# A change to a kernel

A Trainium2 kernel in Tile for eight cores. Each change is traced through the code before it is run; then its result is given, and at the end why.

## The inputs

From the reference program:

~~~python
kernel_name = 'mk_seq_preln_d1_jaxref_r4_cc7249'
~~~

The reference program's inputs, by name, type and shape, before any split over the cores:

~~~text
L0_attn_x: bfloat16 [16, 512, 256]
L0_attn_Wq: bfloat16 [256, 256]
L0_attn_bq: bfloat16 [256]
L0_attn_Wk: bfloat16 [256, 256]
L0_attn_bk: bfloat16 [256]
L0_attn_Wv: bfloat16 [256, 256]
L0_attn_bv: bfloat16 [256]
L0_attn_Wo: bfloat16 [256, 256]
L0_ffn_router_w: bfloat16 [8, 256]
L0_ffn_router_b: bfloat16 [8]
L0_ffn_temperature: bfloat16 [1]
L0_ffn_wg: bfloat16 [8, 256, 512]
L0_ffn_wp: bfloat16 [8, 256, 512]
L0_ffn_wo: bfloat16 [8, 512, 256]
~~~

## The kernel

This version passes the check below.

~~~python
from concourse import bass, mybir
from concourse.masks import make_identity
from concourse.libnrt import PhysicalAddress, get_dma_mask_from_physical, logical_to_physical_core_id
FP = mybir.dt.float32
BF = mybir.dt.bfloat16
U32 = mybir.dt.uint32
A = mybir.ActivationFunctionType
O = mybir.AluOpType
X = mybir.AxisListType.X
CAP = 168
ROWS = 192
def input_shard_spec():
    return {"L0_attn_x": (("core_a", "core_b", "hbm"), None, None)}
def kernel(tc, ins, outs):
    nc = tc.nc
    v, s, g_, pe = nc.vector, nc.scalar, nc.gpsimd, nc.tensor
    x = ins["L0_attn_x"]
    out = outs[0]
    ALL = [list(range(8))]
    with tc.sbuf_pool(name="const", bufs=1) as cp, tc.sbuf_pool(name="work", bufs=2) as wp_, \
            tc.psum_pool(name="pm", bufs=2) as pm:
        ES = {mybir.EngineType.PE, mybir.EngineType.Activation, mybir.EngineType.DVE}
        ordered = tc.manual_schedule(engines=ES | {mybir.EngineType.Pool})
        ordered.__enter__()
        early = tc.manual_schedule(engines={mybir.EngineType.SP})
        early.__enter__()
        xs = cp.tile([128, 8, 256], BF, name="xs")
        wn = {}
        for nm in ("k", "q"):
            wn[nm] = cp.tile([128, 2, 256], BF, name="wn" + nm)
        def ldx(eng, c0, n):
            b = c0 // 4
            eng.dma_start(out=xs[:, c0:c0 + n, :], in_=x[b].rearrange("(c p) e -> p c e", p=128)[:, c0 - 4 * b:c0 - 4 * b + n, :])
        def ldw(eng, t, nm):
            eng.dma_start(out=t[:], in_=ins[nm][:, :].rearrange("(c p) e -> p c e", p=128))
        ldx(nc.sync, 0, 2)
        ldx(s, 2, 2)
        ldw(nc.sync, wn["q"], "L0_attn_Wq")
        ldw(s, wn["k"], "L0_attn_Wk")
        wv_n = cp.tile([128, 2, 256], BF, name="wvn")
        bqk = cp.tile([4, 2, 4, 32], BF, name="bqk")
        bv = cp.tile([128, 256], BF, name="bv")
        ident = cp.tile([128, 128], BF, name="ident")
        make_identity(nc, ident[:])
        halfc = cp.tile([128, 4], FP, name="halfc")
        g_.memset(halfc[:], -0.5)
        v.memset(bqk[:], 0.0)
        for k, nm in enumerate(("q", "k")):
            nc.sync.dma_start(out=bqk[:, k, :, 0:16], in_=ins["L0_attn_b" + nm][:].rearrange("(g i d) -> g i d", g=4, i=4))
        ldw(nc.sync, wv_n, "L0_attn_Wv")
        warm = cp.tile([128, 4], FP, name="warm")
        s.activation(warm[:], halfc[:], A.Exp)
        nc.sync.dma_start(out=bv[:], in_=ins["L0_attn_bv"][:].partition_broadcast(128))
        ldx(nc.sync, 4, 4)
        wo_n = cp.tile([128, 2, 256], BF, name="won")
        nc.sync.dma_start(out=wo_n[:], in_=ins["L0_attn_Wo"][:, :].rearrange("(c p) e -> p c e", p=128))
        rb = cp.tile([128, 8], BF, name="rb")
        nc.sync.dma_start(out=rb[:], in_=ins["L0_ffn_router_b"][:].partition_broadcast(128))
        tmp = cp.tile([128, 1], BF, name="tmp")
        nc.sync.dma_start(out=tmp[:], in_=ins["L0_ffn_temperature"][:].partition_broadcast(128))
        rw_n = cp.tile([8, 256], BF, name="rwn")
        nc.sync.dma_start(out=rw_n[:], in_=ins["L0_ffn_router_w"][:, :])
        xrT = []
        for b in range(2):
            t = cp.tile([128, 2, 512], BF, name=f"xrT{b}")
            nc.sync.dma_start_transpose(out=t[:], in_=x[b])
            xrT.append(t)
        wg = cp.tile([128, 8, 2, 512], BF, name="wg")
        wpp = cp.tile([128, 8, 2, 512], BF, name="wpp")
        wo = cp.tile([128, 8, 4, 256], BF, name="wo")
        for e in range(8):
            nc.sync.dma_start(out=wg[:, e], in_=ins["L0_ffn_wg"][e].rearrange("(c p) f -> p c f", p=128))
            nc.sync.dma_start(out=wpp[:, e], in_=ins["L0_ffn_wp"][e].rearrange("(c p) f -> p c f", p=128))
            nc.sync.dma_start(out=wo[:, e], in_=ins["L0_ffn_wo"][e].rearrange("(c p) f -> p c f", p=128))
        ohs = [[cp.tile([128, 4, 2, ROWS], BF, name=f"oh{b}{k}") for k in range(4)] for b in range(2)]
        hs = [cp.tile([128, 4, ROWS], BF, name=f"h{k}") for k in range(4)]
        ind = cp.tile([128, 4], FP, name="ind")
        sel4 = ident[:].rearrange("p (a b) -> p a b", a=4)
        augq = cp.tile([128, 512], BF, name="augq")
        augk = cp.tile([128, 512], BF, name="augk")
        v.memset(augq[:], 0.0)
        wT = {}
        for nm in ("k", "q"):
            wT[nm] = cp.tile([128, 2, 16, 32], BF, name="wT" + nm)
            v.memset(wT[nm][:, :, :, 16:32], 0.0)
        for r in (16, 17, 18):
            v.tensor_reduce(ind[:, r - 16:r - 15], sel4[:, :, r], X, O.add)
        v.tensor_scalar(augk[:], augq[:], ind[:, 2:3], None, O.add)
        v.tensor_copy(augq[:, 0:1], ind[:, 0:1])
        v.tensor_copy(augq[:, 511:512], ind[:, 1:2])
        v.tensor_scalar(augk[:, 511:512], ind[:, 0:1], -4.0e9, ind[:, 2:3], O.mult, O.add)
        v.tensor_scalar(augk[:, 0:1], ind[:, 1:2], -4.0e9, ind[:, 2:3], O.mult, O.add)
        aug = {"q": augq, "k": augk}
        bqkf = {nm: cp.tile([128, 4], FP, name=f"bf{nm}") for nm in ("q", "k")}
        identf = cp.tile([128, 128], FP, name="identf")
        ones = cp.tile([128, 128], FP, name="ones")
        onesb = cp.tile([128, 128], BF, name="onesb")
        io8i = cp.tile([128, 8], mybir.dt.int32, name="io8i")
        io8 = cp.tile([128, 8], FP, name="io8")
        base8 = cp.tile([128, 8], FP, name="base8")
        triu = cp.tile([128, 128], BF, name="triu")
        ioci = cp.tile([128, CAP], mybir.dt.int32, name="ioci")
        ioc = cp.tile([128, CAP], BF, name="ioc")
        def late_consts():
            for b in range(2):
                g_.memset(vA[b][:, :, :, 16:32], 1.0)
            g_.memset(onesb[:], 1.0)
            g_.tensor_copy(identf[:], ident[:])
            g_.memset(ones[:], 1.0)
            g_.iota(io8i[:], pattern=[[1, 8]], base=0, channel_multiplier=0)
            g_.tensor_copy(io8[:], io8i[:])
            g_.tensor_scalar(base8[:], io8[:], float(ROWS), None, O.mult)
            g_.memset(triu[:], 1.0)
            g_.affine_select(out=triu[:], in_=triu[:], pattern=[[1, 128]], base=0, channel_multiplier=-1, compare_op=O.is_gt, fill=0.0)
            g_.iota(ioci[:], pattern=[[1, CAP]], base=0, channel_multiplier=0)
            g_.tensor_copy(ioc[:], ioci[:])
            for b in range(2):
                for o in ohs[b]:
                    g_.memset(o[:, :, :, CAP:ROWS], 0.0)
            for h in hs:
                g_.memset(h[:, :, CAP:ROWS], 0.0)
        invT = cp.tile([128, 1], FP, name="invT")
        sumrw = cp.tile([128, 8], FP, name="sumrw")
        rwT = cp.tile([128, 2, 8], BF, name="rwT")
        woT = cp.tile([128, 2, 272], BF, name="woT")
        wvT = cp.tile([128, 2, 256], BF, name="wvT")
        def mm(shape, dt=FP, nm="mm"):
            return pm.tile(list(shape), dt, name=nm, tag="mm")
        def prep_qk(nm, eng):
            pt = mm([128, 2, 256], BF)
            for c in range(2):
                for f in range(2):
                    pe.transpose(pt[:, c, 128 * f:128 * f + 128], wn[nm][:, f, 128 * c:128 * c + 128], ident[:])
            src = pt[:].rearrange("p c (h d) -> p c h d", h=16)
            (s.copy if eng is s else v.tensor_copy)(wT[nm][:, :, :, 0:16], src)
        def prep_v():
            pt = mm([128, 2, 256], BF)
            for c in range(2):
                for f in range(2):
                    pe.transpose(pt[:, c, 128 * f:128 * f + 128], wv_n[:, f, 128 * c:128 * c + 128], ident[:])
            v.tensor_copy(wvT[:], pt[:])
        def prep_o():
            pt = mm([128, 2, 256], BF)
            for c in range(2):
                for f in range(2):
                    pe.transpose(pt[:, c, 128 * f:128 * f + 128], wo_n[:, f, 128 * c:128 * c + 128], ident[:])
            v.tensor_copy(woT[:, :, 0:256], pt[:])
            ptr = mm([128, 2, 8], BF)
            for c in range(2):
                pe.transpose(ptr[:, c, :], rw_n[:, 128 * c:128 * c + 128], ident[0:8, 0:8])
            v.tensor_copy(rwT[:], ptr[:])
        def prep_r():
            pM = mm([128, 3, 8])
            for c in range(2):
                for f in range(2):
                    pe.matmul(pM[:, c, :], wo_n[:, f, 128 * c:128 * c + 128], rwT[:, f, :], start=f == 0, stop=f == 1)
            for f in range(2):
                pe.matmul(pM[:, 2, :], onesb[:], rwT[:, f, :], start=f == 0, stop=f == 1)
            mh = wp_.tile([128, 2, 8], FP, name="mh")
            v.tensor_copy(woT[:, :, 256:264], pM[:, 0:2, :])
            v.tensor_copy(mh[:], woT[:, :, 256:264])
            v.tensor_tensor(woT[:, :, 264:272], pM[:, 0:2, :], mh[:], O.subtract)
            v.tensor_copy(sumrw[:], pM[:, 2, :])
            v.tensor_scalar(invT[:], tmp[:], 0.1, None, O.max)
            v.reciprocal(invT[:], invT[:])
        def lnstats(src):
            st = wp_.tile([128, 4, 6], FP, name="st1")
            mv = wp_.tile([128, 4, 2], FP, name="mv1")
            rs = wp_.tile([128, 4], FP, name="rs1")
            for c in range(4):
                v.bn_stats(st[:, c, :], src[:, c, :])
                v.bn_aggr(mv[:, c, :], st[:, c, :])
            g_.tensor_scalar(rs[:], mv[:, :, 1], 1e-5, None, O.add)
            g_.tensor_tensor(rs[:], rs[:], halfc[:], O.pow)
            return mv, rs
        def lnapply(src, dst, mv, rs, eng):
            for c in range(4):
                eng.tensor_scalar(dst[:, c, :], src[:, c, :], mv[:, c, 0:1], rs[:, c:c + 1], O.subtract, O.mult)
        def tr_tok(src, dst, copy):
            pt = mm([128, 2, 512], BF)
            for e in range(2):
                for c in range(4):
                    pe.transpose(pt[:, e, 128 * c:128 * c + 128], src[:, c, 128 * e:128 * e + 128], ident[:])
            copy(dst[:], pt[:])
        ap_cm = tc.sbuf_pool(name="att", bufs=1)
        ap_ = ap_cm.__enter__()
        qT, kT, vA, xT1 = [], [], [], []
        for b in range(2):
            qT.append(ap_.tile([128, 4, 512], BF, name=f"qt{b}"))
            kT.append(ap_.tile([128, 4, 512], BF, name=f"kt{b}"))
            va = ap_.tile([128, 4, 16, 32], BF, name=f"va{b}")
            vA.append(va)
            xT1.append(ap_.tile([128, 2, 512], BF, name=f"xT{b}"))
        def ln1(b, eng):
            xn = ap_.tile([128, 4, 256], BF, name="xn", bufs=1)
            src = xs[:, 4 * b:4 * b + 4]
            lnapply(src, xn, *lnstats(src), eng)
            return xn
        def qk(b, gi, nm, cuts=(0, 512), dst=None, xT=None):
            dst = (qT[b] if nm == "q" else kT[b])[:, gi, :] if dst is None else dst[:]
            xT = xT or xT1[b]
            ps = mm([128, 512])
            for c in range(2):
                pe.matmul(ps[:], wT[nm][:, c, 4 * gi:4 * gi + 4, :].rearrange("p a b -> p (a b)"), xT[:, c, :], start=c == 0, stop=c == 1)
            for lo, hi in zip(cuts, cuts[1:]):
                v.scalar_tensor_tensor(dst[:, lo:hi], ps[:, lo:hi], bqkf[nm][:, gi:gi + 1], aug[nm][:, lo:hi], O.add, O.add)
        def vproj(b, t2, dst=None, xT=None):
            dst, xT = dst or vA[b], xT or xT1[b]
            ps = mm([128, 2, 256])
            for t in range(2):
                for c in range(2):
                    pe.matmul(ps[:, t, :], xT[:, c, 128 * (2 * t2 + t):128 * (2 * t2 + t) + 128], wvT[:, c, :], start=c == 0, stop=c == 1)
            v.tensor_tensor(dst[:, 2 * t2:2 * t2 + 2, :, 0:16], ps[:].rearrange("p t (h d) -> p t h d", h=16),
                            bv[:].rearrange("p (h d) -> p h d", h=16).unsqueeze(1).to_broadcast([128, 2, 16, 16]), O.add)
        mine = [cp.tile([128, 1024], BF, name=f"mine{b}") for b in range(2)]
        rcp = cp.tile([128, 2, 4, 2, 8], FP, name="rcp")
        attk = [cp.tile([128, 4, 256], BF, name=f"attk{b}") for b in range(2)]
        def scores(u, pr):
            b, gi, kc = u
            ps = psc.tile([128, 2, 512], FP, name="ps", tag="ps")
            for j in range(2):
                r = 32 * (2 * pr + j)
                pe.matmul(ps[:, j, :], kT[b][r:r + 32, gi, 128 * kc:128 * kc + 128], qT[b][r:r + 32, gi, :],
                          start=True, stop=True, tile_position=(r, 0))
            return ps
        def expo(ps):
            p = ap_.tile([128, 2, 512], BF, name="p", bufs=15)
            s.activation(p[:], ps[:], A.Exp, scale=0.25)
            return p
        po = [None]
        def pv(m, q, pts):
            b, gi, pr, j = m // 4, m % 4, q // 2, q % 2
            if not j:
                po[0] = mm([128, 4, 2, 32])
            o = po[0]
            for t in range(4):
                for k in range(4):
                    pe.matmul(o[:, t, j, :], pts[k][pr][:, j, 128 * t:128 * t + 128], vA[b][:, k, 4 * gi + 2 * pr + j, :],
                              start=k == 0, stop=k == 3)
            if j:
                rc = rcp[:, b, gi, pr, :].rearrange("p (t i) -> p t i", t=4)
                v.reciprocal(rc, o[:, :, :, 16])
                h = 4 * gi + 2 * pr
                v.tensor_tensor(attk[b][:, :, 16 * h:16 * h + 32].rearrange("p t (i d) -> p t i d", i=2), o[:, :, :, 0:16],
                                rc.unsqueeze(3).to_broadcast([128, 4, 2, 16]), O.mult)
        def wt(nm, shape=(128, 4, 8), dt=FP):
            return wp_.tile(list(shape), dt, name=nm)
        def b4(a):
            return a.unsqueeze(2).to_broadcast([128, 4, 8])
        def b8(a):
            return a.unsqueeze(1).to_broadcast([128, 4, 8])
        res = [None, None]
        state = [{}, {}]
        fl = cp.tile([128, 4], FP, name="fl")
        def after(b, tail):
            ev = v.tensor_copy
            def ev2(dst, src):
                s.copy(dst[:, 0], src[:, 0])
                v.tensor_copy(dst[:, 1], src[:, 1])
            st = state[b]
            def keep(key, make):
                if key not in st:
                    st[key] = make()
                return st[key]
            def s_att():
                st["aT"] = wp_.tile([128, 2, 512], BF, name="aT", bufs=1)
                tr_tok(attk[b], st["aT"], ev2 if tail else ev)
                keep("x1", lambda: wp_.tile([128, 4, 256], FP, name="x1"))
                keep("L", lambda: wt("L"))
                keep("st", lambda: wt("st", (128, 4, 6)))
                keep("mv", lambda: wt("mv", (128, 4, 2)))
                keep("rs", lambda: wt("rs", (128, 4)))
                keep("xn", lambda: wp_.tile([128, 4, 256], BF, name="xn2"))
            def s_wo(ts):
                def go():
                    for t in ts:
                        ps = (tm if tail else mm)([128, 272])
                        for c in range(2):
                            pe.matmul(ps[:], st["aT"][:, c, 128 * t:128 * t + 128], woT[:, c, :], start=c == 0, stop=False)
                        for c in range(2):
                            pe.matmul(ps[:, 256:264], xrT[b][:, c, 128 * t:128 * t + 128], rwT[:, c, :], start=False, stop=c == 1 and not tail)
                        if tail:
                            pe.matmul(ps[:, 0:256], ident[:], xs[:, 4 * b + t, :], start=False, stop=True)
                            s.copy(st["x1"][:, t, :], ps[:, 0:256])
                        else:
                            v.tensor_tensor(st["x1"][:, t, :], ps[:, 0:256], xs[:, 4 * b + t, :], O.add)
                        v.tensor_reduce(st["L"][:, t, :], ps[:, 256:272].rearrange("p (a e) -> p e a", a=2), X, O.add)
                        if tail:
                            v.bn_stats(st["st"][:, t, :], ps[:, 0:256])
                            v.bn_aggr(st["mv"][:, t, :], st["st"][:, t, :])
                    for t in () if tail else ts:
                        v.bn_stats(st["st"][:, t, :], st["x1"][:, t, :])
                        v.bn_aggr(st["mv"][:, t, :], st["st"][:, t, :])
                return go
            def s_ln():
                mv, rs, L = st["mv"], st["rs"], st["L"]
                g_.tensor_scalar(rs[:], mv[:, :, 1], 1e-5, None, O.add)
                g_.tensor_tensor(rs[:], rs[:], halfc[:], O.pow)
                t1 = wt("t1")
                v.tensor_tensor(t1[:], b4(mv[:, :, 0]), b8(sumrw[:]), O.mult)
                v.tensor_tensor(L[:], L[:], t1[:], O.subtract)
                v.tensor_tensor(L[:], L[:], b4(rs[:]), O.mult)
                v.tensor_tensor(L[:], L[:], b8(rb[:]), O.add)
                rm = wt("rm", (128, 4))
                v.tensor_reduce(rm[:], L[:], X, O.max)
                v.tensor_tensor(L[:], L[:], b4(rm[:]), O.subtract)
                lnapply(st["x1"], st["xn"], mv, rs, g_)
                g_.tensor_tensor(st["x1"][:], st["x1"][:], st["xn"][:], O.add)
            def s_c1():
                pt = mm([8, 4, 128])
                for t in range(4):
                    pe.transpose(pt[:, t, :], st["L"][:, t, :], identf[:])
                keep("cm", lambda: wt("cm", (8, 1)))
                v.tensor_reduce(st["cm"][:], pt[:].rearrange("p a b -> p (a b)"), X, O.max)
            def s_c2():
                pcm = mm([128, 8])
                pe.matmul(pcm[:], st["cm"][:].to_broadcast([8, 128]), identf[0:8, 0:8], start=True, stop=True)
                L = st["L"]
                v.tensor_tensor(L[:], L[:], b8(pcm[:]), O.subtract)
                keep("K", lambda: wt("K"))
            def s_c3():
                L = st["L"]
                s.activation(st["K"][:], L[:], A.Exp, scale=invT[:])
                keep("r", lambda: wt("rsk", (128, 4)))
                keep("c", lambda: wt("csk", (128, 8)))
                keep("G", lambda: wt("G"))
                keep("R", lambda: wt("R", dt=BF))
                v.tensor_reduce(st["r"][:], st["K"][:], X, O.add)
                v.reciprocal(st["r"][:], st["r"][:])
                v.tensor_tensor(st["R"][:], st["K"][:], b4(st["r"][:]), O.mult)
            def s_it(it):
                def go():
                    K, r, c, G = st["K"], st["r"], st["c"], st["G"]
                    pc = mm([128, 8])
                    for t in range(4):
                        pe.matmul(pc[:], onesb[:], st["R"][:, t, :], start=t == 0, stop=t == 3)
                    v.reciprocal(c[:], pc[:])
                    v.tensor_tensor(G[:], K[:], b8(c[:]), O.mult)
                    if it < 2:
                        v.tensor_reduce(r[:], G[:], X, O.add)
                        v.reciprocal(r[:], r[:])
                        v.tensor_tensor(st["R"][:], K[:], b4(r[:]), O.mult)
                    else:
                        s_m()
                return go
            def s_m():
                r, G = st["r"], st["G"]
                v.tensor_tensor(G[:], G[:], b4(r[:]), O.mult)
                m8 = keep("m8", lambda: wt("m8"))
                ix = wt("ix", dt=U32)
                for t in range(4):
                    v.max(m8[:, t, :], G[:, t, :])
                for t in range(4):
                    v.max_index(ix[:, t, :], m8[:, t, :], G[:, t, :])
                ixf = wt("ixf", (128, 4, 2))
                v.tensor_copy(ixf[:], ix[:, :, 0:2])
                o1 = keep("o1", lambda: wt("o1"))
                m = keep("m", lambda: wt("m", dt=BF))
                v.tensor_tensor(o1[:], b8(io8[:]), b4(ixf[:, :, 0]), O.is_equal)
                v.tensor_tensor(m[:], b8(io8[:]), b4(ixf[:, :, 1]), O.is_equal)
                v.tensor_tensor(m[:], o1[:], m[:], O.add)
                st["oh"] = ohs[b]
            def s_top():
                m = st["m"]
                pr = mm([128, 4, 8])
                pe.matmul(pr[:], triu[:], m[:], start=True, stop=False)
                for d in range(1, 4):
                    pe.matmul(pr[:, d:4, :], onesb[:], m[:, 0:4 - d, :], start=False, stop=d == 3)
                rk = keep("rk", lambda: wt("rk"))
                v.scalar_tensor_tensor(rk[:], pr[:], 1.0, m[:], O.add, O.mult)
                v.tensor_scalar(rk[:], rk[:], -1.0, None, O.add)
                v.tensor_reduce(fl[:, 1 + b:2 + b], rk[:].rearrange("p a b -> p (a b)"), X, O.max)
                if b:
                    v.tensor_scalar(fl[:, 1:3], fl[:, 1:3], float(CAP), None, O.is_ge)
            def gates_ops():
                G, m, m8 = st["G"], st["m"], st["m8"]
                q, gm = wt("q", (128, 4)), wt("gm")
                gk = keep("gk", lambda: wt("gk", (128, 4, 2)))
                gw = keep("gw", lambda: wt("gw", dt=BF))
                keep("idx", lambda: wt("idx", (128, 2, 4), U32))
                ov = keep("ov", lambda: wt("ov"))
                res[b] = (st["xn"], st["x1"], gw, st["oh"], st["idx"], gk)
                return [
                    lambda: v.tensor_reduce(q[:], G[:], X, O.add),
                    lambda: v.tensor_tensor(gm[:], G[:], m[:], O.mult),
                    lambda: v.tensor_scalar(q[:], q[:], 1e-8, 1e-8, O.add, O.mult),
                    lambda: v.tensor_scalar(ov[:], st["rk"][:], float(CAP), None, O.is_ge),
                    lambda: v.tensor_tensor(q[:], q[:], m8[:, :, 0], O.add),
                    lambda: v.tensor_tensor(q[:], q[:], m8[:, :, 1], O.add),
                    lambda: v.reciprocal(q[:], q[:]),
                    lambda: v.tensor_tensor(gk[:], m8[:, :, 0:2], q[:].unsqueeze(2).to_broadcast([128, 4, 2]), O.mult),
                    lambda: v.tensor_tensor(gw[:], gm[:], b4(q[:]), O.mult),
                ]
            def s_gates():
                for f in gates_ops():
                    f()
            st["gates_ops"] = gates_ops
            def rows_ops():
                pos, p1, rows = wt("pos"), wt("p1"), wt("rows", (128, 2, 4))
                rk, m, ov = st["rk"], st["m"], st["ov"]
                return [
                    lambda: v.tensor_tensor(pos[:], rk[:], b8(base8[:]), O.add),
                    lambda: v.scalar_tensor_tensor(pos[:], ov[:], 4096.0, pos[:], O.mult, O.add),
                    lambda: v.tensor_scalar(pos[:], pos[:], 4.0 * ROWS if b else 8.0 * ROWS, None, O.min),
                    lambda: v.tensor_tensor(p1[:], st["o1"][:], pos[:], O.mult),
                    lambda: v.tensor_tensor(pos[:], m[:], pos[:], O.mult),
                    lambda: v.tensor_reduce(rows[:, 0, :], p1[:], X, O.add),
                    lambda: v.tensor_reduce(rows[:, 1, :], pos[:], X, O.add),
                    lambda: v.tensor_tensor(rows[:, 1, :], rows[:, 1, :], rows[:, 0, :], O.subtract),
                    lambda: v.tensor_copy(st["idx"][:], rows[:]),
                ]
            def s_rows():
                for f in rows_ops():
                    f()
            st["rows_ops"] = rows_ops
            def oh_ops(k):
                return [lambda e=e, t=t: v.tensor_scalar(st["oh"][k][:, t, e, 0:CAP], ioc[:], st["rk"][:, t, 2 * k + e:2 * k + e + 1], None, O.is_equal)
                        for e in range(2) for t in range(4)]
            st["oh_ops"] = oh_ops
            def s_oh(k, v=v):
                def go():
                    for e in range(2):
                        for t in range(4):
                            v.tensor_scalar(st["oh"][k][:, t, e, 0:CAP], ioc[:], st["rk"][:, t, 2 * k + e:2 * k + e + 1], None, O.is_equal)
                return go
            wos = [s_wo(range(4))] if tail else [s_wo((0, 1)), s_wo((2, 3))]
            return [s_att] + wos + [s_ln, s_c1] + ([lambda: (s_c2(), s_c3())] if tail else [s_c2, s_c3]) + [s_it(i) for i in range(3)] + [s_top] + ([s_oh(0), s_gates, s_oh(3, g_), s_oh(1), s_oh(2)] if tail else
                    [s_oh(0), s_gates, s_oh(1, g_), s_oh(2, g_), s_oh(3)]) + [s_rows]
        tp_ = ptl = None
        def tm(shape, dt=FP):
            return ptl.tile(list(shape), dt, name="tm", tag="tm") if phase[0] else mm(shape, dt)
        phase = [0]
        def copy(dst, src):
            (s.copy if phase[0] else v.tensor_copy)(dst, src)
        yd = [nc.dram_tensor("yd0", [8 * ROWS + 1, 256], BF), nc.dram_tensor("yd1", [4 * ROWS + 1, 256], BF)]
        zrow = cp.tile([1, 256], BF, name="zrow")
        v.memset(zrow[:], 0.0)
        for b in range(2):
            nc.sync.dma_start(out=yd[b][(8 - 4 * b) * ROWS:(8 - 4 * b) * ROWS + 1, :], in_=zrow[:])
        class Sparse:
            def __init__(self, b):
                self.b = b
                self.xg, self.H, self.PO = {}, {}, {}
                self.xn, self.acc, self.gw, self.oh, self.idx, self.gk = res[b]
                self.ohf = [o[:].rearrange("p t e s -> p t (e s)") for o in self.oh]
            def gather(self, e):
                pgt = tm([128, 2, CAP])
                for d in range(2):
                    for t in range(4):
                        pe.matmul(pgt[:, d, :], self.xn[:, t, 128 * d:128 * d + 128], self.oh[e // 2][:, t, e % 2, 0:CAP], start=t == 0, stop=t == 3)
                xg = cp.tile([128, 2, CAP], BF, name="xg", bufs=6)
                self.xg[e] = xg
                return lambda: copy(xg[:], pgt[:])
            def weigh(self):
                self.ohg = [tp_.tile([128, 4, 2, ROWS], BF, name=f"ohg{k}") for k in (2, 3)]
                self.ohT = tp_.tile([128, 4, 6, 128], BF, name="ohT")
                for t in range(4):
                    for k in (2, 3):
                        g_.tensor_tensor(self.ohg[k - 2][:, t], self.oh[k][:, t], self.gw[:, t, 2 * k:2 * k + 2].unsqueeze(2).to_broadcast([128, 2, ROWS]), O.mult)
            def gp(self, e, f2):
                if not f2:
                    self.H[e] = hs[e % 4]
                if not phase[0]:
                    for f in (2 * f2, 2 * f2 + 1):
                        ps = mm([128, 2, CAP])
                        for k, w in enumerate((wg, wpp)):
                            for c in range(2):
                                pe.matmul(ps[:, k, :], w[:, e, c, 128 * f:128 * f + 128], self.xg[e][:, c, :], start=c == 0, stop=c == 1)
                        rg = cp.tile([128, 2, CAP], BF, name="rg", bufs=3)
                        v.tensor_scalar(rg[:, 0, :], ps[:, 0, :], 0.0, None, O.max)
                        v.tensor_tensor(self.H[e][:, f, 0:CAP], ps[:, 1, :], rg[:, 0, :], O.mult)
                    return None
                pg = tm([128, 2, CAP])
                pp = tm([128, 2, CAP])
                for w, dst in ((wg, pg), (wpp, pp)):
                    for f in range(2):
                        for c in range(2):
                            pe.matmul(dst[:, f, :], w[:, e, c, 128 * (2 * f2 + f):128 * (2 * f2 + f) + 128], self.xg[e][:, c, :], start=c == 0, stop=c == 1)
                def ev():
                    rg = cp.tile([128, 2, CAP], BF, name="rg", bufs=3)
                    s.activation(rg[:], pg[:], A.Relu)
                    v.tensor_tensor(self.H[e][:, 2 * f2:2 * f2 + 2, 0:CAP], pp[:], rg[:], O.mult)
                return ev
            def trans(self, t):
                pT = mm([128, 6, 128], BF)
                for T in range(6):
                    pe.transpose(pT[:, T, :], self.ohg[T // 3][:, t].rearrange("p e s -> p (e s)")[:, 128 * (T % 3):128 * (T % 3) + 128], ident[:])
                return lambda: s.copy(self.ohT[:, t], pT[:])
            def yy(self, ep):
                if not ep:
                    self.Y = (tp_ if self.b else cp).tile([128, 12, 256], BF, name=f"Y{self.b}")
                y0, y1, y2 = tm([128, 256]), tm([128, 256]), tm([128, 256])
                H0, H1 = self.H[2 * ep], self.H[2 * ep + 1]
                for f in range(4):
                    pe.matmul(y0[:], H0[:, f, 0:128], wo[:, 2 * ep, f, :], start=f == 0, stop=f == 3)
                for f in range(4):
                    pe.matmul(y1[0:64, :], H0[:, f, 128:192], wo[:, 2 * ep, f, :], start=f == 0, stop=f == 3, tile_position=(0, 0))
                    pe.matmul(y1[64:128, :], H1[:, f, 0:64], wo[:, 2 * ep + 1, f, :], start=f == 0, stop=f == 3, tile_position=(0, 64))
                for f in range(4):
                    pe.matmul(y2[:], H1[:, f, 64:192], wo[:, 2 * ep + 1, f, :], start=f == 0, stop=f == 3)
                def ev():
                    T, Y = 3 * ep, self.Y
                    for k, y in enumerate((y0, y1, y2)):
                        s.copy(Y[:, T + k, :], y[:])
                    if not self.b or ep < 2:
                        nc.sync.dma_start(out=yd[self.b][128 * T:128 * T + 384, :].rearrange("(k p) d -> p k d", p=128), in_=Y[:, T:T + 3, :])
                return ev
            def out(self, t):
                return mine[self.b][:, 256 * t:256 * t + 256]
            def comb(self, t, last):
                if not last:
                    self.PO[t] = tm([128, 256])
                po = self.PO[t]
                for T in range(9, 12) if last else range(6, 9):
                    pe.matmul(po[:], self.ohT[:, t, T - 6, :], self.Y[:, T, :], start=T == 6, stop=T == 11)
                if not last:
                    return None
                return lambda: v.tensor_tensor(self.out(t), po[:], self.acc[:, t, :], O.add)
            def fetch(self):
                self.yg = tp_.tile([128, 2, 4, 256], BF, name="yg", bufs=2)
                for t in range(4):
                    for k in range(2):
                        g_.indirect_dma_start(out=self.yg[:, k, t, :], out_offset=None, in_=yd[self.b][:, :],
                                              in_offset=bass.IndirectOffsetOnAxis(ap=self.idx[:, k, t:t + 1], axis=0))
            def mix(self, t):
                acc, gk = self.acc[:, t, :], self.gk
                v.scalar_tensor_tensor(acc, self.yg[:, 0, t, :], gk[:, t, 0:1], acc, O.mult, O.add)
                v.scalar_tensor_tensor(acc if self.b else self.out(t), self.yg[:, 1, t, :], gk[:, t, 1:2], acc, O.mult, O.add)
        drip = []
        def run(seq, n=1):
            ev = None
            for f in seq:
                nev = f()
                if ev:
                    ev()
                ev = nev
                for _ in range(min(n, len(drip))):
                    drip.pop(0)()
                yield
            if ev:
                ev()
        def pieces_a(S):
            seq = [lambda: S.gather(0), lambda: S.gather(1)]
            for ep in range(4):
                for e in (2 * ep, 2 * ep + 1):
                    seq += [lambda e=e: S.gp(e, 0), lambda e=e: S.gp(e, 1)]
                    if e + 2 < 8:
                        seq.append(lambda e=e: S.gather(e + 2))
                    if e == 2 * ep and ep:
                        seq.append(lambda ep=ep: S.yy(ep - 1))
            return run(seq + [lambda: None, lambda: S.yy(3)])
        def pieces_b(S, Sa):
            part = lambda t, last: lambda: S.comb(t, last)
            mix = lambda t: lambda: S.mix(t)
            tr = lambda t: lambda: S.trans(t)
            seq = [lambda: S.gather(0), lambda: S.gather(1)]
            for ep in range(4):
                for e in (2 * ep, 2 * ep + 1):
                    seq += [lambda e=e: S.gp(e, 0), lambda e=e: S.gp(e, 1)]
                    if e == 2:
                        seq.append(lambda: S.yy(0))
                    if e == 4:
                        seq.append(S.fetch)
                    if e + 2 < 8:
                        seq.append(lambda e=e: S.gather(e + 2))
                    if e in (3, 4):
                        seq += [lambda e=e: Sa.mix(2 * e - 6), lambda e=e: Sa.mix(2 * e - 5)]
                    if e == 3:
                        seq += [S.weigh, lambda: S.yy(1)]
                    if e == 6:
                        seq.append(tr(0))
            seq += [mix(0), lambda: S.yy(2), mix(1), lambda: S.yy(3), tr(1), part(0, 0), part(0, 1), tr(2), mix(2), part(1, 0), part(1, 1), tr(3), mix(3), part(2, 0), part(2, 1),
                    part(3, 0), part(3, 1)]
            return run(seq, 2)
        I32 = mybir.dt.int32
        flags = cp.tile([1, 4], I32, name="flags")
        def range_ops():
            r2 = rcp[:].rearrange("p a b c d -> p (a b c d)")
            return [
                lambda: v.tensor_reduce(fl[:, 0:1], r2, X, O.max),
                lambda: v.tensor_reduce(fl[:, 3:4], r2, X, O.min),
                lambda: v.tensor_scalar(fl[:, 0:1], fl[:, 0:1], 1e30, None, O.is_gt),
                lambda: v.tensor_scalar(fl[:, 3:4], fl[:, 3:4], 1e-30, None, O.is_lt),
                lambda: v.tensor_tensor(fl[:, 0:1], fl[:, 0:1], fl[:, 3:4], O.add),
                lambda: v.memset(fl[:, 3:4], 0.0),
            ]
        def s_flags():
            ps = mm([1, 8])
            pe.matmul(ps[:, 0:4], ones[:, 0:1], fl[:], start=True, stop=True)
            v.tensor_copy(flags[:], ps[:, 0:4])
            v.tensor_tensor(flags[:, 3:4], flags[:, 0:1], flags[:, 1:2], O.max)
            v.tensor_tensor(flags[:, 3:4], flags[:, 3:4], flags[:, 2:3], O.max)
        ALLE = [mybir.EngineType.PE, mybir.EngineType.Activation, mybir.EngineType.DVE, mybir.EngineType.Pool, mybir.EngineType.SP]
        def flag(ap, engines=ALLE):
            return nc.values_load(ap, engines=engines)
        def dense(b, e, fb, xT, gov):
            h = fb.tile([128, 4, 512], BF, name="fh")
            for f in range(4):
                pg, pp = tm([128, 512]), tm([128, 512])
                for w, dst in ((wg, pg), (wpp, pp)):
                    for c in range(2):
                        pe.matmul(dst[:], w[:, e, c, 128 * f:128 * f + 128], xT[:, c, :], start=c == 0, stop=c == 1)
                r = fb.tile([128, 512], BF, name="fr")
                s.activation(r[:], pg[:], A.Relu)
                v.tensor_tensor(h[:, f, :], pp[:], r[:], O.mult)
            acc = res[b][1]
            for t in range(4):
                y = tm([128, 256])
                for f in range(4):
                    pe.matmul(y[:], h[:, f, 128 * t:128 * t + 128], wo[:, e, f, :], start=f == 0, stop=f == 3)
                v.scalar_tensor_tensor(acc[:, t, :], y[:], gov[:, t, e:e + 1], acc[:, t, :], O.mult, O.add)
        def mend_overflow(b, fb):
            st = state[b]
            xT = fb.tile([128, 2, 512], BF, name=f"fxT{b}")
            tr_tok(st["xn"], xT, v.tensor_copy)
            gov = fb.tile([128, 4, 8], FP, name=f"fgov{b}")
            v.tensor_tensor(gov[:], st["gw"][:], st["ov"][:], O.mult)
            cnt = fb.tile([1, 8], I32, name=f"fcnt{b}")
            ps = mm([1, 8])
            for t in range(4):
                pe.matmul(ps[:], ones[:, 0:1], st["ov"][:, t, :], start=t == 0, stop=t == 3)
            v.tensor_copy(cnt[:], ps[:])
            for e in range(8):
                with tc.If(flag(cnt[0:1, e:e + 1]) > 0):
                    dense(b, e, fb, xT, gov)
        def mend_softmax(fb):
            q1, k1 = fb.tile([128, 512], BF, name="fq"), fb.tile([128, 512], BF, name="fk")
            va, xT = fb.tile([128, 4, 16, 32], BF, name="fva"), fb.tile([128, 2, 512], BF, name="fxT")
            p, pT = fb.tile([128, 512], BF, name="fp"), fb.tile([128, 4, 128], BF, name="fpT")
            mx, rc, xn = fb.tile([128, 1], FP, name="fmx"), fb.tile([128, 1], FP, name="frc"), fb.tile([128, 4, 256], BF, name="fxn")
            v.memset(va[:, :, :, 16:32], 1.0)
            for b in range(2):
                src = xs[:, 4 * b:4 * b + 4]
                lnapply(src, xn, *lnstats(src), v)
                tr_tok(xn, xT, v.tensor_copy)
                for t2 in range(2):
                    vproj(b, t2, va, xT)
                for gi in range(4):
                    qk(b, gi, "q", dst=q1, xT=xT)
                    qk(b, gi, "k", dst=k1, xT=xT)
                    for i in range(4):
                        h, r = 4 * gi + i, 32 * i
                        for t in range(4):
                            sc = tm([128, 512])
                            pe.matmul(sc[:], q1[r:r + 32, 128 * t:128 * t + 128], k1[r:r + 32, :], start=True, stop=True, tile_position=(r, 0))
                            v.tensor_reduce(mx[:], sc[:], X, O.max)
                            v.tensor_scalar(mx[:], mx[:], -0.25, None, O.mult)
                            s.activation(p[:], sc[:], A.Exp, scale=0.25, bias=mx[:])
                            pt = mm([128, 4, 128], BF)
                            for k in range(4):
                                pe.transpose(pt[:, k, :], p[:, 128 * k:128 * k + 128], ident[:])
                            v.tensor_copy(pT[:], pt[:])
                            o = mm([128, 32])
                            for k in range(4):
                                pe.matmul(o[:], pT[:, k, :], va[:, k, h, :], start=k == 0, stop=k == 3)
                            v.reciprocal(rc[:], o[:, 16:17])
                            v.tensor_scalar(attk[b][:, t, 16 * h:16 * h + 16], o[:, 0:16], rc[:], None, O.mult)
            for b in range(2):
                for f in after(b, True):
                    f()
            for _ in pieces_a(SA[0]):
                pass
            s_flags()
        def mend():
            with tc.sbuf_pool(name="fb", bufs=1) as fb:
                with tc.If(flag(flags[0:1, 0:1]) > 0):
                    mend_softmax(fb)
                for b in range(2):
                    with tc.If(flag(flags[0:1, 1 + b:2 + b]) > 0):
                        mend_overflow(b, fb)
        def prelude():
            xn = ap_.tile([128, 4, 256], BF, name="xn", bufs=1)
            st = wp_.tile([128, 4, 6], FP, name="st0")
            mv = wp_.tile([128, 4, 2], FP, name="mv0")
            rs = wp_.tile([128, 4], FP, name="rs0")
            nb = wp_.tile([128, 4], FP, name="nb0")
            for hf in range(2):
                for c in (2 * hf, 2 * hf + 1):
                    v.bn_stats(st[:, c, :], xs[:, c, :])
                for c in (2 * hf, 2 * hf + 1):
                    v.bn_aggr(mv[:, c, :], st[:, c, :])
                h2 = slice(2 * hf, 2 * hf + 2)
                g_.tensor_scalar(rs[:, h2], mv[:, h2, 1], 1e-5, None, O.add)
                g_.tensor_tensor(rs[:, h2], rs[:, h2], halfc[:, 0:2], O.pow)
            late_consts()
            prep_qk("q", s)
            prep_qk("k", s)
            pb = mm([128, 2, 4], BF)
            for k in range(2):
                pe.transpose(pb[:, k, :], bqk[:, k].rearrange("g i d -> g (i d)"), ident[0:4, 0:4])
            pt = mm([128, 2, 512], BF)
            for hf in range(2):
                h2 = slice(2 * hf, 2 * hf + 2)
                c = 2 * hf
                v.scalar_tensor_tensor(nb[:, h2], mv[:, h2, 0], -1.0, rs[:, h2], O.mult, O.mult)
                v.tensor_scalar(xn[:, c, :], xs[:, c, :], mv[:, c, 0:1], rs[:, c:c + 1], O.subtract, O.mult)
                c += 1
                s.activation(xn[:, c, :], xs[:, c, :], A.Identity, bias=nb[:, c:c + 1], scale=rs[:, c:c + 1])
                for c in (2 * hf, 2 * hf + 1):
                    for e in range(2):
                        pe.transpose(pt[:, e, 128 * c:128 * c + 128], xn[:, c, 128 * e:128 * e + 128], ident[:])
                if not hf:
                    for k, nm in enumerate(("q", "k")):
                        v.tensor_copy(bqkf[nm][:], pb[:, k, :])
            v.tensor_copy(xT1[0][:, 0, :], pt[:, 0, :])
            s.copy(xT1[0][:, 1, :], pt[:, 1, :])
            prep_v()
            qk(0, 0, "q")
            qk(0, 0, "k", (0, 128, 512))
        prelude()
        early.__exit__(None, None, None)
        units = [(b, gi, kc) for b in range(2) for gi in range(4) for kc in range(4)]
        bg = {}
        def at(n, f):
            bg.setdefault(n, []).append(f)
        xnb = []
        jobs = [lambda: qk(0, 1, "q"), lambda: qk(0, 1, "k"), lambda: vproj(0, 0), lambda: vproj(0, 1),
                lambda: qk(0, 2, "q"), lambda: qk(0, 2, "k"), lambda: tr_tok(xnb[0], xT1[1], v.tensor_copy),
                lambda: qk(0, 3, "q"), lambda: qk(0, 3, "k"), prep_o, prep_r]
        jobs += [lambda: qk(1, 0, "q"), lambda: qk(1, 0, "k"), lambda: vproj(1, 0), lambda: vproj(1, 1)]
        jobs += [lambda: qk(1, 1, "q"), lambda: qk(1, 1, "k"), lambda: qk(1, 2, "q"), lambda: qk(1, 2, "k"), lambda: qk(1, 3, "q"), lambda: qk(1, 3, "k")]
        slot = [0, 1, 2, 3, 4, 5, 6, 7, 8, 9, 10, 10, 11, 12, 13, 14, 15, 18, 21, 22, 24]
        for n, f in zip(slot, jobs):
            at(n, f)
        at(1, lambda: xnb.append(ln1(1, g_)))
        SA = []
        stages = after(0, False)
        mid = {25: stages.pop(6)}
        bg.setdefault(24, []).insert(0, stages.pop(5))
        for n, f in zip((18, 19, 20, 21, 23, 25, 26, 27, 28, 28, 29, 28, 28), stages):
            at(n, f)
        pa = []
        def start_a():
            SA.append(Sparse(0))
            pa.append(pieces_a(SA[0]))
        at(29, start_a)
        for n in range(30, 32):
            at(n, lambda: next(pa[0]))
        psc_cm = tc.psum_pool(name="psc", bufs=3)
        psc = psc_cm.__enter__()
        pend = [scores(units[0], 0), scores(units[0], 1)]
        pts = {}
        for n, u in enumerate(units):
            ps = [expo(pend[0])]
            mid.get(n, lambda: None)()
            ps.append(expo(pend[1]))
            pts.setdefault(n // 4, []).append(ps)
            if n + 1 < len(units):
                pend = [scores(units[n + 1], 0), scores(units[n + 1], 1)]
            if n >= 4:
                m, q = n // 4 - 1, n % 4
                for q in ((2 * q, 2 * q + 1) if q < 2 else ()) if m == 3 else (q,):
                    pv(m, q, pts[m])
            for f in bg.get(n, []):
                f()
        for q in range(4):
            pv(7, q, pts[7])
        phase[0] = 1
        psc_cm.__exit__(None, None, None)
        ap_cm.__exit__(None, None, None)
        pt_cm = tc.psum_pool(name="ptl", bufs=6, reuse_waits="tile")
        ptl = pt_cm.__enter__()
        def send_all():
            with tc.collective(replica_groups=ALL, shared_outs=[e[:] for e in every], sems=8) as cc:
                for arm in tc.SwitchCoreId([mybir.EngineType.Pool, mybir.EngineType.SP], n=256):
                    first = arm.logical - arm.logical % 8
                    phys = [logical_to_physical_core_id(first + r, arm.node_id_4, trn_type="TRN2") for r in range(8)]
                    masks = [get_dma_mask_from_physical(p, phys[0]) for p in phys]
                    me = arm.logical % 8
                    to = PhysicalAddress.from_phys(phys[0])
                    quarter = lambda k: mine[k // 4][:, 256 * (k % 4):256 * (k % 4) + 256]
                    if me:
                        for k in range(8):
                            cc.remote_dma(every[k][:, me - 1, :], quarter(k), remote_sem=cc.sems[k],
                                          pid=to.pnc, routing_id=to.rid, dma_engine_mask=masks[me])
                    else:
                        cc.wait_entry_barrier(synchronizes=[])
                        to_out = out.rearrange("(r b) (t p) d -> b t p r d", b=2, p=128)
                        for k in range(8):
                            cc.wait_inc(cc.sems[k], sum(bin(m).count("1") for m in masks[1:]), acquire=[every[k][:]])
                        for k in range(8):
                            nc.sync.dma_start(out=to_out[k // 4, k % 4, :, 0], in_=quarter(k))
                            nc.sync.dma_start(out=to_out[k // 4, k % 4, :, 1:], in_=every[k][:])
        ev_cm = tc.sbuf_pool(name="ev", bufs=1, reuse_waits="tile")
        ev_ = ev_cm.__enter__()
        every = [ev_.tile([128, 7, 256], BF, name=f"every{k}") for k in range(8)]
        gen = pa[0]
        next(gen)
        chain = after(1, True)
        chain.insert(10, s_flags)
        chain, rest = chain[:-4], chain[-4:]
        chain[-1] = lambda: drip.extend(state[1]["gates_ops"]())
        for i, (f, k) in enumerate(zip(chain, (2, 1, 5, 2, 2, 2, 2, 4, 2, 1, 0, 0))):
            f()
            if i == 1:
                stages[-2]()
                drip += range_ops()
                drip += state[0]["rows_ops"]()
            for _ in range(k):
                next(gen, None)
        for _ in gen:
            pass
        rest[0]()
        while drip:
            drip.pop(0)()
        def finish():
            nonlocal tp_
            drip.extend(state[1]["oh_ops"](1) + state[1]["oh_ops"](2) + state[1]["rows_ops"]())
            with tc.sbuf_pool(name="tail", bufs=1, reuse_waits="tile") as tp_:
                SA[0].fetch()
                for _ in pieces_b(Sparse(1), SA[0]):
                    pass
        with tc.If(flag(flags[0:1, 3:4]) > 0, preferred_fallthrough_block=False) as cmp:
            mend()
            finish()
        with cmp.Else():
            finish()
        ordered.__exit__(None, None, None)
        send_all()
        pt_cm.__exit__(None, None, None)
        ev_cm.__exit__(None, None, None)
~~~

## The check

Each version is built for the chip and then run in the instruction-level simulator with its race detector on. The run must end, and the outputs must be finite and agree with the reference within bounds. A version can fail by a data race, a semaphore race, a deadlock, NaN or inf, wrong values, a read of memory that it has not written, or a refusal by the build. The simulator fills memory that was never written with NaN and refuses most reads of bytes that still belong to an earlier tile. Tile gives a tile its slot at its first write; tiles of one tag take their slots in the order in which the code first writes them, while other ready work may be reordered; a deadlock over slots is found when the kernel is built.

## Change 1, to the kernel above

~~~diff
--- before.py
+++ after.py
@@ -252,7 +252,8 @@
         res = [None, None]
         state = [{}, {}]
         fl = cp.tile([128, 4], FP, name="fl")
-        def after(b, tail):
+        cmx = cp.tile([128, 2], FP, name="cmx")
+        def after(b, tail, robust=False):
             ev = v.tensor_copy
             def ev2(dst, src):
                 s.copy(dst[:, 0], src[:, 0])
@@ -317,9 +318,9 @@
                 pe.matmul(pcm[:], st["cm"][:].to_broadcast([8, 128]), identf[0:8, 0:8], start=True, stop=True)
                 L = st["L"]
                 v.tensor_tensor(L[:], L[:], b8(pcm[:]), O.subtract)
-                keep("K", lambda: wt("K"))
             def s_c3():
                 L = st["L"]
+                keep("K", lambda: wt("K"))
                 s.activation(st["K"][:], L[:], A.Exp, scale=invT[:])
                 keep("r", lambda: wt("rsk", (128, 4)))
                 keep("c", lambda: wt("csk", (128, 8)))
@@ -342,6 +343,8 @@
                         v.tensor_tensor(st["R"][:], K[:], b4(r[:]), O.mult)
                     else:
                         s_m()
+                    if not it:
+                        v.tensor_reduce(cmx[:, b:b + 1], c[:], X, O.max)
                 return go
             def s_m():
                 r, G = st["r"], st["G"]
@@ -424,7 +427,7 @@
                             v.tensor_scalar(st["oh"][k][:, t, e, 0:CAP], ioc[:], st["rk"][:, t, 2 * k + e:2 * k + e + 1], None, O.is_equal)
                 return go
             wos = [s_wo(range(4))] if tail else [s_wo((0, 1)), s_wo((2, 3))]
-            return [s_att] + wos + [s_ln, s_c1] + ([lambda: (s_c2(), s_c3())] if tail else [s_c2, s_c3]) + [s_it(i) for i in range(3)] + [s_top] + ([s_oh(0), s_gates, s_oh(3, g_), s_oh(1), s_oh(2)] if tail else
+            return [s_att] + wos + [s_ln] + ([s_c1, s_c2] if robust else []) + [s_c3] + [s_it(i) for i in range(3)] + [s_top] + ([s_oh(0), s_gates, s_oh(3, g_), s_oh(1), s_oh(2)] if tail else
                     [s_oh(0), s_gates, s_oh(1, g_), s_oh(2, g_), s_oh(3)]) + [s_rows]
         tp_ = ptl = None
         def tm(shape, dt=FP):
@@ -534,6 +537,8 @@
                 if ev:
                     ev()
                 ev = nev
+                if ev and not phase[0]:
+                    ev = ev()
                 for _ in range(min(n, len(drip))):
                     drip.pop(0)()
                 yield
@@ -579,6 +584,8 @@
             return [
                 lambda: v.tensor_reduce(fl[:, 0:1], r2, X, O.max),
                 lambda: v.tensor_reduce(fl[:, 3:4], r2, X, O.min),
+                lambda: v.tensor_tensor(fl[:, 0:1], fl[:, 0:1], cmx[:, 0:1], O.max),
+                lambda: v.tensor_tensor(fl[:, 0:1], fl[:, 0:1], cmx[:, 1:2], O.max),
                 lambda: v.tensor_scalar(fl[:, 0:1], fl[:, 0:1], 1e30, None, O.is_gt),
                 lambda: v.tensor_scalar(fl[:, 3:4], fl[:, 3:4], 1e-30, None, O.is_lt),
                 lambda: v.tensor_tensor(fl[:, 0:1], fl[:, 0:1], fl[:, 3:4], O.add),
@@ -656,7 +663,7 @@
                             v.reciprocal(rc[:], o[:, 16:17])
                             v.tensor_scalar(attk[b][:, t, 16 * h:16 * h + 16], o[:, 0:16], rc[:], None, O.mult)
             for b in range(2):
-                for f in after(b, True):
+                for f in after(b, True, True):
                     f()
             for _ in pieces_a(SA[0]):
                 pass
@@ -719,22 +726,22 @@
                 lambda: qk(0, 3, "q"), lambda: qk(0, 3, "k"), prep_o, prep_r]
         jobs += [lambda: qk(1, 0, "q"), lambda: qk(1, 0, "k"), lambda: vproj(1, 0), lambda: vproj(1, 1)]
         jobs += [lambda: qk(1, 1, "q"), lambda: qk(1, 1, "k"), lambda: qk(1, 2, "q"), lambda: qk(1, 2, "k"), lambda: qk(1, 3, "q"), lambda: qk(1, 3, "k")]
-        slot = [0, 1, 2, 3, 4, 5, 6, 7, 8, 9, 10, 10, 11, 12, 13, 14, 15, 18, 21, 22, 24]
+        slot = [0, 1, 2, 3, 4, 5, 6, 7, 8, 9, 10, 10, 11, 12, 13, 14, 15, 18, 21, 22, 23]
         for n, f in zip(slot, jobs):
             at(n, f)
         at(1, lambda: xnb.append(ln1(1, g_)))
         SA = []
         stages = after(0, False)
-        mid = {25: stages.pop(6)}
-        bg.setdefault(24, []).insert(0, stages.pop(5))
-        for n, f in zip((18, 19, 20, 21, 23, 25, 26, 27, 28, 28, 29, 28, 28), stages):
+        mid = {23: stages[4]}
+        for n, f in zip((18, 19, 20, 21, 24, 25, 26, 27, 27, 27, 27), stages[:4] + stages[5:10] + stages[11:13]):
             at(n, f)
         pa = []
         def start_a():
             SA.append(Sparse(0))
             pa.append(pieces_a(SA[0]))
-        at(29, start_a)
-        for n in range(30, 32):
+        at(27, lambda: drip.extend(state[0]["gates_ops"]()))
+        at(27, start_a)
+        for n in range(28, 32):
             at(n, lambda: next(pa[0]))
         psc_cm = tc.psum_pool(name="psc", bufs=3)
         psc = psc_cm.__enter__()
@@ -787,15 +794,16 @@
         gen = pa[0]
         next(gen)
         chain = after(1, True)
-        chain.insert(10, s_flags)
+        chain.insert(9, s_flags)
         chain, rest = chain[:-4], chain[-4:]
         chain[-1] = lambda: drip.extend(state[1]["gates_ops"]())
-        for i, (f, k) in enumerate(zip(chain, (2, 1, 5, 2, 2, 2, 2, 4, 2, 1, 0, 0))):
+        for i, (f, k) in enumerate(zip(chain, (2, 1, 5, 2, 2, 2, 3, 2, 1, 0, 0))):
             f()
             if i == 1:
                 stages[-2]()
-                drip += range_ops()
                 drip += state[0]["rows_ops"]()
+            if i == 4:
+                drip[:0] = range_ops()
             for _ in range(k):
                 next(gen, None)
         for _ in gen:
~~~

### Trace

1. The hunks, in order.
   - `cmx` [128,2] FP32 is added in `cp`, and `after` gains `robust`.
   - `keep("K")` moves from `s_c2` to `s_c3`.
   - `s_it` writes `cmx[:, b:b+1]` at trip 0.
   - The stage list drops `s_c1` and `s_c2` unless `robust`.
   - `run` evicts at once in phase 0.
   - `range_ops` gains two maxima, 6 ops to 8.
   - `mend_softmax` passes `robust`.
   - The last `qk` moves from unit 24 to 23, the stage slots change, and block 0's gates go to `drip`. `start_a` moves to 27 and there are four early `next` calls.
   - In the tail chain `s_flags` goes to index 9, the trip counts change and `range_ops` is queued at i==4.

2. Stage indices for `after(0, False)`: 0 att, 1 wo01, 2 wo23, 3 ln, 4 c3, 5-7 it0..it2, 8 top, 9 oh0, 10 gates, 11 oh1, 12 oh2, 13 oh3, 14 rows. `mid = {23: stages[4]}` is c3. The zip joins 11 slots to 4+5+2 = 11 stages: att 18, wo 19 and 20, ln 21, it0 24, it1 25, it2 26, then top, oh0, oh1 and oh2 at 27. Gates go to drip at 27, and `stages[-2]` is still `s_oh(3)`. `s_ln` at 21 writes `L` before c3 at 23 reads it, and c3 creates K, r, c, G and R before it0. Nothing is lost or doubled.

3. Does dropping the column maximum change values? `s_ln` still does `L - rm`, so each row's maximum is 0. The removed step subtracted each expert's maximum over 512 tokens. An expert that is the top choice of at least one token already has column maximum exactly 0, so the subtraction was of zero. For an expert that tops no token, the start of the three normalisations would shift. With 8 experts and 512 drawn tokens this is unlikely, and repeated row and column scaling damps it. Overflow of `c` is caught by `cmx` against 1e30. The routing inputs are not printed, so a small doubt over values remains.

4. `cmx`: who writes it before `range_ops` reads it? Column 0 is written by it0 of block 0 at unit 24. Column 1 is written by it0 of block 1, which is chain index 4 (att, wo, ln, c3, it0). `f()` runs before `if i == 4: drip[:0] = range_ops()`. Both columns are therefore written before the maxima are even queued. The reduce [128,8] to [128,1] on VectorE and the `tensor_tensor` on SBUF operands starting at partition 0 are legal.

5. Are the eight range ops popped before `s_flags` reads `fl`? `pieces_a` has 2 + 16 + 6 + 3 + 2 = 29 steps. Four run at units 28-31 and one at `next(gen)`: 5. The counts (2,1,5,2,...) give 7 after i=0, 8 after i=1, 13 after i=2 and 15 after i=3. From i=4 the steps are 2, 2, 3, 2, 1, so 25 have run before i=9. The generator is not exhausted. Eight range ops are popped by the first step after i=7, leaving two pops for older work. `fl[:, 3:4]` gets its zero before `s_flags`. `s_top` of block 1 at i=7 writes `fl[:, 2:3]` and `fl[:, 1:3]`, columns disjoint from 0 and 3. This order holds because VectorE follows code order under the manual schedule and Tile supplies the waits.

6. The dripped gates of block 0. `gates_ops()` is called at unit 27 after `s_top`, so G, m, m8 and rk exist. The call itself sets `res[0]`, and `start_a`, registered after it, reads `res[0]`. Nine gate ops drip one per step: 7 before i=1, the rest at steps 8 and 9. `rows_ops` is appended at i==1, behind the remaining two. `ov` is the fourth gate op, so it is written before the second rows op. By i==4, 15 pops have taken 9 gates and 6 rows. Inserting range ops ahead of the last three rows ops breaks no dependency. Leftovers go in the remaining `gen` steps or in `while drip`. `gk` and `idx` are thus written before `fetch` and `mix`.

7. Tail chain: 14 stages, 15 with `s_flags` at 9, after oh0 at 8. `chain[:-4]` keeps 0..10 and its last is gates, replaced by the drip lambda. `rest` is oh3, oh1, oh2, rows, and `rest[0]` is oh3 on Pool. Eleven counts match eleven entries; the slicing holds.

8. `ev = ev()` in phase 0: could a non-callable come back? The gather closure calls `copy`, which has no return, so None results. `gp` in phase 0 itself returns None. At the phase switch no eviction is pending, and step 5 is `gather(2)` in `ptl`.

9. PSUM tag "mm" has two slots. At unit 28 `pv(6,0)` opens `po`, then gather(0) takes the other slot and is evicted at once. Unit 29 closes `po`. At unit 30 `pv(6,2)` opens `po`, and `gp(0,0)` takes two `ps` tiles one after another. Does the second wait for `po`, closed only at 31? The VectorE reads of the first `ps` come before the second allocation, so its slot is freed. Allocation is from free slots; unit 10 (`po` open, then `prep_o` and `prep_r`) already relies on that. At 27, `pv(5,3)` closes `po` before `s_top`.

10. The newly exercised phase-0 `gp`: `ps` [128,2,168] FP32 is 1344 bytes, inside one 2 KiB bank. Group k=0 is complete before k=1's start clears the bits; the Trainium skill's PSUM page says that clears bits and not data. `rg[:, 0, :]` is written then read, and the multiply has one PSUM input, as that page requires. `hs[0]` columns 168-191 are zeroed by `late_consts`. `wg` and `wpp` arrive by SP DMAs that wait on nothing from PE.

11. In the tail, tag "tm" has six slots. The peak is a pending `yy` with 3 plus `gp` with 2 = 5. At `s_wo` the pending `gp(1,1)` holds 2 and each of the four tiles is read out in turn, so no slot cycle appears.

12. The moved `qk(1, 3, "k")` at 23 precedes `scores(units[28])`, issued at 27. In `mend`, `cm` is a fresh `wp_` tile written by `s_c1` and read by `s_c2` in the same block, like `t1` and `rm`. The space growth is tens of bytes per partition.

13. The riskiest new access is the read of `cmx` with `fl` ahead of `s_flags`. It is closed by `if i == 4: drip[:0] = range_ops()` with ten steps before index 9. The remaining doubts are the values for an expert that tops no token and slot handling inside the `If`. Neither is shown to fail, so a pass is forecast.

Verdict before the run: it passes the check (chance of passing: 84 in 100).

### Result

The version passed the check.

## Why change 1 passed

A near version deadlocked:

~~~text
concourse.bass_interp.DeadlockException: Deadlock detected!
Tile mm_1437 (needed by I-1438, InstMatmult from kernel.py::471) is waiting for a slot of tag 'mm' (without tag= or offset=, a tile's tag is its name) of pool 'pm' (bufs=2); all of that tag's slots are held by mm_1398, mm_1420.
If the tiles on a line above must be live at the same time, raise bufs= for their tag or give some of them another tag.
Core 0, ins I-1439, InstMatmult from kernel.py::471 deadlocked waiting for instruction I-1438, InstMatmult from kernel.py::471 to start in instruction I-1439
[cut]
~~~

From that version to this one:

~~~diff
--- before.py
+++ after.py
@@ -538,4 +538,6 @@
                     ev()
                 ev = nev
+                if ev and not phase[0]:
+                    ev = ev()
                 for _ in range(min(n, len(drip))):
                     drip.pop(0)()
~~~

The tightest place is tag `mm`, with `bufs=2`, in the new phase-0 steps at units 28 to 31. At unit 30 `pv(6,2)` opens `po`, which stays live until `pv(6,3)` at unit 31. `gp(0,0)` then needs a `ps` from the same tag. Only one slot is left for it, so nothing else may be pending.

The line that ensures this is `if ev and not phase[0]:` with `ev = ev()`. It copies each gather's `pgt` out in the step that fills it, and leaves `ev` as None.

Without that line, `nev = f()` runs before the old `ev()`. The `pgt` of `gather(1)`, written at unit 29, is then still unread at unit 30. It and `po` hold both slots when `ps` is first written.

The message fits. Counted from the hunk headers, line 471 is the matmul into `ps` in the phase-0 branch of `gp`, so `mm_1437` is `ps`; `mm_1398` and `mm_1420` are then the `pgt` of `gather(1)` and `po`. From 1420 to 1437 there is room for one tile and the 16 matmuls of `pv(6,2)`.

The cycle closes because VectorE is in `manual_schedule`. The pending `copy` follows the `ps` reads of `gp` on VectorE, and `po` is released only after later PE work. The rule comes from the message and the code: tiles live at once must fit `bufs`.

On a chip. No chip run of this version is shown, and a pass in the simulator leaves that open.

The trace in hindsight. The forecast was right. Step 9 decided it, with step 8 on the returned None: `po` plus one `ps` at unit 30 fits two slots only because the gather was "evicted at once".

Step 9 has one false detail: "unit 10 (`po` open, then `prep_o` and `prep_r`)". In `slot`, `prep_o` falls at 9; unit 10 holds `prep_r` and `qk(1, 0, "q")`. The precedent of two tiles in turn beside `po` survives.

The counts of 29 generator steps, 25 before `s_flags`, and 11 chain entries recount correctly.

Step 13 named `cmx` as the riskiest access, though the near version broke at `mm`. The result settles step 3's values doubt for the drawn inputs only. Step 3 rested on unprinted inputs. Whether the run entered `mend` is not printed.

To carry over. When generator steps with delayed evictions move to where another tile of the same PSUM tag stays open across steps, count the pending tile, the open tile and the new one against `bufs` at each step.
